# A change to a kernel

A Trainium2 kernel in raw Bass. Each change is traced through the code before it is run; then its result is given, and at the end why.

## The inputs

From the reference program:

~~~python
kernel_name = 'mk_recurrent_d1_jaxref_r8_0c49fc'
~~~

The reference program's inputs, by name, type and shape:

~~~text
L0_attn_x: float32 [2, 512, 512]
L0_attn_wq_a: float32 [192, 512]
L0_attn_q_norm_w: float32 [192]
L0_attn_wq_b: float32 [6144, 192]
L0_attn_wkv_a: float32 [128, 512]
L0_attn_kv_norm_w: float32 [64]
L0_attn_wkv_b: float32 [8192, 64]
L0_attn_wo: float32 [512, 4096]
L0_ffn_W_base: float32 [512, 512]
L0_ffn_b_base: float32 [512]
L0_ffn_W_router: float32 [8, 512]
L0_ffn_lora_A: float32 [8, 16, 512]
L0_ffn_lora_B: float32 [8, 512, 16]
~~~

## The kernel

This version passes the check below.

~~~python
import concourse.bass as bass
from concourse import mybir
from contextlib import ExitStack
f32 = mybir.dt.float32
f32r = mybir.dt.float32r
f16 = mybir.dt.float16
bf16 = mybir.dt.bfloat16
u32 = mybir.dt.uint32
ALU = mybir.AluOpType
ACT = mybir.ActivationFunctionType
AX = mybir.AxisListType
P = 128
B, S, D = 2, 512, 512
NT = B * S // P
KD = D // P
NH, NOPE, ROPE, VD = 32, 128, 64, 128
QL, KL = 192, 64
NE, R = 8, 16
EPS_LN, EPS_RMS = 1e-5, 1e-6
LORA_SCALE = 32.0 / 16.0
NQ = S // P
GT = 2
HP = 2
NP = NH // HP
GP = 2
NI = NP // GP
UPI = GP * B * HP
NU = NI * UPI
SPI = UPI * NQ
NN = NU * NQ
OPI = GP * B
NO = NI * OPI
C1 = QL + KL + ROPE + NE * R + NE
cQ, cC, cK, cH, cL = 0, QL, QL + KL, QL + KL + ROPE, QL + KL + ROPE + NE * R
PS = 1024.0
MASKED = -1e37
CONSTS = 9
wQ = 0
wR = wQ + HP * 256
wK = wR + 2 * HP * ROPE
WAF = wK + HP * KL
wV = 0
wO = wV + HP * KL
WMF = wO + HP * D
def fillers(it, s):
    pair, uu, qt = it * GP + s // 16, (s % 16) // 4, s % 4
    out = []
    if qt == 2 and UPI * it + s // 4 + 3 < NU:
        out.append(("q", UPI * it + s // 4 + 3))
    if uu == 0 and qt == 3 and pair + 1 < NP:
        out.append(("A", pair + 1))
    if s % 8 == 5 and OPI * it + s // 8 >= 1:
        out.append(("OT", OPI * it + s // 8 - 1))
    if s in (4, 5) and it == 0:
        out.append(("HT", s - 4))
    if s in OUT_STEPS:
        out.append(("out", NT * (it - 1) + OUT_STEPS.index(s)) if it else ("ffn", OUT_STEPS.index(s)))
    if s in M_STEPS:
        out.append(("M", GP * it + M_STEPS.index(s)))
    return out
OUT_STEPS = [7, 8, 11, 12, 15, 16, 17, 20]
M_STEPS = [24, 28]
SWAP = [i ^ 1 for i in range(32)]
START = [("A", 0), ("q", 0), ("q", 1), ("q", 2)]
DRAIN = [("OT", NO - 1)] + [("out", NT * (NI - 1) + t) for t in range(NT)]
RING = {}
for _item in START + [i for it in range(NI) for s in range(SPI) for i in fillers(it, s)] + DRAIN:
    RING[_item] = len(RING)
ORDER = list(RING)
DR = {_item: _n + 1 for _n, _item in enumerate(i for i in ORDER if i[0] != "q")}
RPI = sum(len(fillers(1, s)) for s in range(SPI))
DPI = RPI - UPI
def W(it, value, rate):
    return value if isinstance(it, int) else it * rate + (value - rate)
def attention_kernel(nc, x, w1, wb, lbt, wp, qw, kvw, bb, cosq, sinq, cosk, sink, identd, maskd, identbd,
                     iotad, out):
    ctx = ExitStack()
    with ctx:
        def sb(name, shape, dt=f32):
            return ctx.enter_context(nc.sbuf_tensor(name, shape, dt))
        def sem(name):
            return ctx.enter_context(nc.semaphore(name))
        bank = [ctx.enter_context(nc.psum_tensor(f"bank{i}", [P, 512], f32)) for i in range(8)]
        sBank, tBank, oBank, rBank = bank[0:2], bank[2:4], bank[4:6], bank[6:8]
        ident = sb("ident", [P, P])
        identb = sb("identb", [P, P], bf16)
        mask = sb("mask", [P, P], bf16)
        CQ = sb("CQ", [P, S])
        SQ = sb("SQ", [P, S])
        CK = sb("CK", [P, NQ, ROPE])
        SK = sb("SK", [P, NQ, ROPE])
        qwb = sb("qwb", [P, QL])
        kvwb = sb("kvwb", [P, KL])
        kvcol = sb("kvcol", [P, 1])
        kvs = sb("kvs", [P, 1])
        bbb = sb("bbb", [P, D])
        iota = sb("iota", [P, NE])
        lbT = sb("lbT", [P, D])
        kTh, kTl = sb("kTh", [P, B * S], f32r), sb("kTl", [P, B * S], f32r)
        ch, cl = sb("ch", [P, NT, KL], f16), sb("cl", [P, NT, KL], f16)
        R1, R2, R3 = (sb(f"R{i}", [P, B * S], f32r) for i in (1, 2, 3))
        gate = sb("gate", [P, NT, D])
        Wbuf = sb("Wbuf", [P, 2 * (WAF + WMF)])
        WA = [Wbuf[:, i * WAF:(i + 1) * WAF] for i in range(2)]
        WM = [Wbuf[:, 2 * WAF + i * WMF:2 * WAF + (i + 1) * WMF] for i in range(2)]
        with ExitStack() as early:
            wbh, wbl = (early.enter_context(nc.sbuf_tensor(n, [P, KD, D], f32r)) for n in ("wbh", "wbl"))
        acc = sb("acc", [P, NT, D])
        xTh, xTl = sb("xTh", [P, KD, B * S], f32r), sb("xTl", [P, KD, B * S], f32r)
        hwT = sb("hwT", [P, NT, P])
        w1raw = Wbuf[:, 0:KD * C1].rearrange("p (k c) -> p k c", k=KD)
        wbraw = Wbuf[:, KD * D:2 * KD * D].rearrange("p (k c) -> p k c", k=KD)
        QWh = [sb(f"QWh{i}", [P, 2, HP, P], f32r) for i in range(2)]
        QWl = [sb(f"QWl{i}", [P, 2, HP, P], f32r) for i in range(2)]
        q32 = [sb(f"q32_{i}", [P, S]) for i in range(2)]
        qs = [sb(f"qs{i}", [P, S]) for i in range(2)]
        Ph = [sb(f"probsTh{i}", [P, S], f16) for i in range(4)]
        Pl = [sb(f"probsTl{i}", [P, S], f16) for i in range(4)]
        nmax = sb("nmax", [P, 8])
        sums = sb("sums", [P, 4, NQ * HP])
        rinv = sb("rinv", [P, 2, NQ * HP])
        s_x = [sem(f"x{t}") for t in range(NT)]
        s_const, s_kconst, s_wbd = sem("constants_loaded"), sem("latent_constants_loaded"), sem("wb_loaded")
        s_w1d = [sem(f"w1_half{i}_loaded") for i in range(2)]
        s_wa = [sem(f"query_weights{i}_loaded") for i in range(2)]
        s_wm = [sem(f"merge_weights{i}_loaded") for i in range(2)]
        s_w1h, s_w1l, s_wbh, s_wbl = sem("w1_high"), sem("w1_low"), sem("wb_high"), sem("wb_low")
        s_dv, s_sq = sem("vector_chain"), sem("sqrt_done")
        s_rms = sem("rms_done")
        s_varq, s_eps = sem("variance_ready"), sem("eps_set")
        s_xn, s_xt, s_xh, s_xl = sem("xn_ready"), sem("xT_psum"), sem("xT_high"), sem("xT_low")
        s_pr, s_prc = sem("proj_psum"), sem("proj_copied")
        s_id, s_cf, s_qn, s_qd, s_kc, s_ch = (sem("identity_loaded"), sem("latents_normed"), sem("qn_ready"),
                                              sem("qn_doubled"), sem("kc_ready"), sem("latents_high"))
        s_ms = sem("mean_squares_ready")
        s_qk, s_qkh, s_qkl = sem("kcqn_psum"), sem("kcqn_high"), sem("kcqn_low")
        s_pool = sem("gpsimd_chain")
        s_ed, s_ex = sem("router_gap_ready"), sem("router_exp")
        s_hw, s_wt = sem("lora_hidden_ready"), sem("expert_weights_ready")
        s_sig, s_g = sem("sigmoid_ready"), sem("gate_ready")
        s_full, s_drained = sem("filler_psum"), sem("filler_drained")
        s_hi = sem("filler_high")
        s_wrh, s_wr = sem("rope_weights_high"), sem("rope_weights_split")
        s_sw = [sem(f"q_swapped{i}") for i in range(2)]
        s_qc, s_qv, s_qa, s_qh, s_ql = sem("q_copied"), sem("q_sin"), sem("q_roped"), sem("q_high"), sem("q_low")
        s_S, s_max, s_exp = sem("scores"), sem("row_max"), sem("row_exp")
        s_T, s_ph, s_pl = sem("probsT"), sem("probsT_high"), sem("probsT_low")
        s_PV, s_ri, s_o = sem("latent_out"), sem("row_sums_inverted"), sem("latent_out_normed")
        s_acc, s_acc0 = sem("acc_added"), sem("acc_zeroed")
        s_fin, s_fm, s_fx, s_xr, s_out = (sem("attn_out_final"), sem("gated"), sem("residual_added"),
                                          sem("x_reloaded"), sem("stored"))
        def unit_of(n):
            return n // NQ
        start_ctx = ExitStack()
        def st(name, shape, dt=f32):
            return start_ctx.enter_context(nc.sbuf_tensor(name, shape, dt))
        w1h, w1l = st("w1h", [P, KD, C1], f32r), st("w1l", [P, KD, C1], f32r)
        xin = [st(f"xin{i}", [P, D]) for i in range(4)]
        xn = [st(f"xn{i}", [P, D]) for i in range(2)]
        pr = st("pr", [P, NT, C1])
        qn = st("qn", [P, NT, 256])
        kc = st("kc", [P, NT, KL + ROPE])
        eps = st("eps", [P, 1])
        stats = st("stats", [P, NT, 6])
        mv = st("mv", [P, NT, 2])
        rstd = st("rstd", [P, NT])
        ms = st("ms", [P, NT, 2])
        cf = st("cf", [P, NT, KL])
        t2 = st("t2", [P, NT, ROPE])
        top = st("top", [P, NT, 8])
        topi = st("topi", [P, NT, 8], u32)
        idx = st("idx", [P, NT, 2])
        gap = st("gap", [P, NT])
        eg = st("eg", [P, NT])
        p12 = st("p12", [P, 2, NT])
        oh = st("oh", [P, 2, NT, NE])
        kvw_s = st("kvw_s", [P, KL])
        hw = st("hw", [P, NT, NE * R])
        start_ctx.close()
        qh = [sb(f"qh{i}", [P, S], f32r) for i in range(4)]
        ql = [sb(f"ql{i}", [P, S], f32r) for i in range(4)]
        Pr = [sb(f"probs{i}", [P, S]) for i in range(4)]
        osb = [sb(f"osb{i}", [P, NQ, P]) for i in range(2)]
        OTh, OTl = sb("OTh", [P, GP, B * S], f32r), sb("OTl", [P, GP, B * S], f32r)
        Mh, Ml = sb("Mh", [P, GP, D], f32r), sb("Ml", [P, GP, D], f32r)
        block = ctx.enter_context(nc.Block())
        x_t = x.rearrange("b (q p) d -> p (b q) d", p=P)
        out_t = out.rearrange("b (q p) d -> p (b q) d", p=P)
        xres = [Wbuf[:, t * D:(t + 1) * D] for t in range(NT)]
        @block.sync
        def _(sp):
            def load_x(t):
                if t >= 4:
                    sp.wait_ge(s_xn, t - 3)
                sp.dma_start(xin[t % 4][:, :], x_t[:, t, :]).then_inc(s_x[t], 16)
            for t in range(4):
                load_x(t)
            sp.dma_start(CK[:, :, :], cosk).then_inc(s_kconst, 16)
            sp.dma_start(SK[:, :, :], sink).then_inc(s_kconst, 16)
            sp.dma_start(qwb[:, :], qw.partition_broadcast(P)).then_inc(s_kconst, 16)
            sp.dma_start(kvwb[:, :], kvw.partition_broadcast(P)).then_inc(s_kconst, 16)
            sp.dma_start(wbraw, wb).then_inc(s_wbd, 16)
            for t in range(4, NT):
                load_x(t)
            def load(it, p, pair, which):
                if which == 0:
                    sp.dma_start(WA[p % 2], wp[pair, :, 0:WAF]).then_inc(s_wa[p % 2], 16)
                else:
                    sp.dma_start(WM[p % 2], wp[pair, :, WAF:WAF + WMF]).then_inc(s_wm[p % 2], 16)
            sp.wait_ge(s_w1l, 2)
            load(0, 0, 0, 0)
            for dst, src in ((CQ, cosq), (SQ, sinq), (identb, identbd), (mask, maskd), (iota, iotad), (lbT, lbt)):
                sp.dma_start(dst[:], src).then_inc(s_const, 16)
            sp.dma_start(bbb[:, :], bb.partition_broadcast(P)).then_inc(s_const, 16)
            for h in range(HP):
                sp.dma_start(kvcol[h * KL:(h + 1) * KL, :], kvw.rearrange("(c a) -> c a", a=1)).then_inc(s_const, 16)
            load(0, 1, 1, 0)
            sp.wait_ge(s_wbl, KD)
            load(0, 0, 0, 1)
            load(0, 1, 1, 1)
            sp.wait_ge(s_drained, DR["A", 0])
            sp.wait_ge(s_wr, 1)
            load(0, 2, 2, 0)
            def swap(it, u):
                i = u % 2
                sp.wait_ge(s_qc, W(it, u + 1, UPI))
                sp.dma_start(qs[i][KL:P:2, :], q32[i][KL + 1:P:2, :]).then_inc(s_sw[i], 16)
                sp.dma_start(qs[i][KL + 1:P:2, :], q32[i][KL:P:2, :]).then_inc(s_sw[i], 16)
            def step(it, k, s):
                for kind, p in fillers(k, s):
                    if kind == "q":
                        swap(it, p)
                for kind, p in fillers(k, s - 3) if s >= 3 else ():
                    if kind in ("A", "M") and p + 2 < NP:
                        sp.wait_ge(s_drained, W(it, DR[kind, p], DPI))
                        if kind == "A":
                            sp.wait_ge(s_wr, W(it, p + 1, GP))
                        nxt = p + 2 if isinstance(it, int) else sp.snap(it * GP + (p + 2 - GP * k))
                        load(it, p, nxt, 0 if kind == "A" else 1)
            for s in range(SPI):
                step(0, 0, s)
            with sp.Fori(1, NI - 2) as i:
                for s in range(SPI):
                    step(i, 1, s)
            for k in (NI - 2, NI - 1):
                for s in range(SPI):
                    step(k, k, s)
            sp.wait_ge(s_drained, DR["M", NP - 1])
            sp.dma_start(Wbuf[:, :].rearrange("p (t d) -> p t d", t=NT), x_t).then_inc(s_xr, 16)
            for t in range(NT):
                sp.wait_ge(s_fx, t + 1)
                sp.dma_start(out_t[:, t, :], acc[:, t, :]).then_inc(s_out, 16)
            sp.wait_ge(s_out, 16 * NT)
        @block.tensor
        def _(pe):
            pe.wait_ge(s_id, 16)
            three = ((0, 0), (0, 1), (1, 0))
            def x_transposes(t):
                pe.wait_ge(s_xn, t + 1)
                if t >= 2:
                    pe.wait_ge(s_xl, t - 1)
                for k in range(KD):
                    mm = pe.transpose(bank[t % 2][:, k * P:(k + 1) * P], xn[t % 2][:, k * P:(k + 1) * P], ident[:, :])
                mm.then_inc(s_xt, 1)
            def project(t):
                pe.wait_ge(s_xl, t + 1)
                if t >= 2:
                    pe.wait_ge(s_prc, t - 1)
                n, tok = 0, slice(t * P, (t + 1) * P)
                for k in range(KD):
                    if t == 0 and k % 2 == 0:
                        pe.wait_ge(s_w1l, k // 2 + 1)
                    for a, b in three:
                        mm = pe.matmul(bank[2 + t % 2][:, 0:C1], (xTh, xTl)[a][:, k, tok],
                                       (w1h, w1l)[b][:, k, :], start=(n == 0), stop=(n == 3 * KD - 1))
                        n += 1
                mm.then_inc(s_pr, 1)
            def key_query_transposes(t):
                if t % GT == 0:
                    g = t // GT
                    pe.wait_ge(s_kc, g + 1)
                    pe.wait_ge(s_qn, g + 1)
                    pe.wait_ge(s_qd, g + 1)
                if t >= 2:
                    pe.wait_ge(s_qkl, t - 1)
                for j, src in enumerate((kc[:, t, :], qn[:, t, 0:P], qn[:, t, P:2 * P])):
                    mm = pe.transpose(bank[4 + t % 2][:, j * P:(j + 1) * P], src, ident[:, :])
                mm.then_inc(s_qk, 1)
            def ring_slot(it, item):
                r = RING[item]
                if r >= 2:
                    kind, i = ORDER[r - 2]
                    if kind == "q":
                        pe.wait_ge(s_qc, W(it, i + 1, UPI))
                    else:
                        pe.wait_ge(s_drained, W(it, DR[kind, i], DPI))
                return rBank[r % 2]
            def absorb(it, p):
                dst = ring_slot(it, ("A", p))
                pe.wait_ge(s_wa[p % 2], W(it, 16 * (p // 2 + 1), 16 * GP // 2))
                w = WA[p % 2]
                for c in range(2):
                    for h in range(HP):
                        o = (c * HP + h) * KL
                        mm = pe.matmul(dst[:, o:o + KL], w[:, wQ + h * 256 + c * P:wQ + h * 256 + (c + 1) * P],
                                       w[:, wK + h * KL:wK + (h + 1) * KL], start=True, stop=True)
                mm.then_inc(s_full, 1)
            def query(it, u):
                p, b, h = u // 4, (u // 2) % 2, u % 2
                dst = ring_slot(it, ("q", u))
                if u % 4 == 0:
                    pe.wait_ge(s_drained, W(it, DR["A", p], DPI))
                    pe.wait_ge(s_wr, W(it, p + 1, GP))
                h_, l_ = QWh[p % 2], QWl[p % 2]
                cols = slice(b * S, (b + 1) * S)
                work = ((h_, 0, R1), (h_, 0, R2), (l_, 0, R1), (h_, 1, R3), (l_, 1, R3))
                for n, (w, c, r) in enumerate(work):
                    mm = pe.matmul(dst[:, :], w[:, c, h, :], r[:, cols], start=(n == 0), stop=(n == 4))
                mm.then_inc(s_full, 1)
            def merge(it, p):
                dst = ring_slot(it, ("M", p))
                pe.wait_ge(s_wm[p % 2], W(it, 16 * (p // 2 + 1), 16 * GP // 2))
                w = WM[p % 2]
                for h in range(HP):
                    mm = pe.matmul(dst[h * KL:(h + 1) * KL, :], w[:, wV + h * KL:wV + (h + 1) * KL],
                                   w[:, wO + h * D:wO + (h + 1) * D], start=True, stop=True)
                mm.then_inc(s_full, 1)
            def out_transposes(it, ob):
                dst = ring_slot(it, ("OT", ob))
                pe.wait_ge(s_o, W(it, ob + 1, OPI))
                for q in range(NQ):
                    mm = pe.transpose(dst[:, q * P:(q + 1) * P], osb[ob % 2][:, q, :], ident[:, :])
                mm.then_inc(s_full, 1)
            def out_project(it, ot):
                g, t = ot // NT, ot % NT
                dst = ring_slot(it, ("out", ot))
                if t == 0:
                    pe.wait_ge(s_drained, W(it, DR["OT", OPI * (g + 1) - 1], DPI))
                n = 0
                for j in range(GP):
                    for a, b in three:
                        mm = pe.matmul(dst[:, :], (OTh, OTl)[a][:, j, t * P:(t + 1) * P], (Mh, Ml)[b][:, j, :],
                                       start=(n == 0), stop=(n == 3 * GP - 1))
                        n += 1
                mm.then_inc(s_full, 1)
            def lora_transposes(it, g):
                dst = ring_slot(it, ("HT", g))
                pe.wait_ge(s_hw, 1)
                for j in range(4):
                    mm = pe.transpose(dst[:, j * P:(j + 1) * P], hw[:, 4 * g + j, :], ident[:, :])
                mm.then_inc(s_full, 1)
            def linear(it, t):
                dst = ring_slot(it, ("ffn", t))
                if t == 0:
                    pe.wait_ge(s_wbl, KD)
                    pe.wait_ge(s_drained, DR["HT", 1])
                n, tok = 0, slice(t * P, (t + 1) * P)
                for k in range(KD):
                    for a, b in three:
                        pe.matmul(dst[:, :], (xTh, xTl)[a][:, k, tok], (wbh, wbl)[b][:, k, :],
                                  start=(n == 0), stop=False)
                        n += 1
                pe.matmul(dst[:, :], hwT[:, t, :], lbT[:, :], start=False, stop=True).then_inc(s_full, 1)
            fill = {"HT": lora_transposes, "ffn": linear, "A": absorb, "q": query, "M": merge, "OT": out_transposes, "out": out_project}
            def scores(it, n):
                u, qt = unit_of(n), n % NQ
                b = (u // 2) % 2
                if qt == 0:
                    pe.wait_ge(s_ql, W(it, u + 1, UPI))
                w = (qt + 1) * P
                dst = sBank[n % 2]
                for m, (a, k) in enumerate(((qh, kTh), (qh, kTl), (ql, kTh))):
                    pe.matmul(dst[:, 0:w], a[u % 4][:, qt * P:(qt + 1) * P], k[:, b * S:b * S + w],
                              start=(m == 0), stop=False)
                pe.matmul(dst[:, w - P:w], identb[:, :], mask[:, :], start=False, stop=True).then_inc(s_S, 1)
            def transposes(it, n):
                pe.wait_ge(s_exp, W(it, n + 1, SPI))
                if n >= 2:
                    pe.wait_ge(s_pl, W(it, n - 1, SPI))
                for k in range(n % NQ + 1):
                    mm = pe.transpose(tBank[n % 2][:, k * P:(k + 1) * P], Pr[n % 4][:, k * P:(k + 1) * P], ident[:, :])
                mm.then_inc(s_T, 1)
            def times_latents(it, n):
                u, qt = unit_of(n), n % NQ
                b, h, ob = (u // 2) % 2, u % 2, u // 2
                pe.wait_ge(s_pl, W(it, n + 1, SPI))
                if h == 0 and qt == 0 and ob >= 2:
                    pe.wait_ge(s_o, W(it, ob - 1, OPI))
                dst = oBank[ob % 2][:, (qt * HP + h) * KL:(qt * HP + h + 1) * KL]
                m, last = 0, 3 * (qt + 1) - 1
                for k in range(qt + 1):
                    for a, c in ((Ph, ch), (Ph, cl), (Pl, ch)):
                        mm = pe.matmul(dst, a[n % 4][:, k * P:(k + 1) * P], c[:, b * NQ + k, :],
                                       start=(m == 0), stop=(m == last))
                        m += 1
                mm.then_inc(s_PV, 1)
            x_transposes(0)
            for t in range(NT):
                if t + 1 < NT:
                    x_transposes(t + 1)
                project(t)
                if t == 3:
                    key_query_transposes(0)
                    key_query_transposes(1)
                if t == 5:
                    key_query_transposes(2)
                    key_query_transposes(3)
                    absorb(0, 0)
                if t == 6:
                    query(0, 0)
            query(0, 1)
            for t in range(NQ, NT):
                key_query_transposes(t)
            def step(it, k, s):
                n = SPI * k + s
                transposes(it, n)
                if n + 2 < NN:
                    scores(it, n + 2)
                for kind, i in fillers(k, s):
                    fill[kind](it, i)
                if n >= 2:
                    times_latents(it, n - 2)
            pe.wait_ge(s_xl, NT)
            pe.wait_ge(s_prc, NT)
            pe.wait_ge(s_const, 16 * CONSTS)
            pe.wait_ge(s_qkl, NT)
            scores(0, 0)
            scores(0, 1)
            query(0, 2)
            for s in range(SPI):
                step(0, 0, s)
            with pe.Fori(1, NI - 1) as i:
                for s in range(SPI):
                    step(i, 1, s)
            for s in range(SPI):
                step(NI - 1, NI - 1, s)
            times_latents(0, NN - 2)
            times_latents(0, NN - 1)
            for kind, i in DRAIN:
                fill[kind](0, i)
        @block.scalar
        def _(act):
            act.dma_start(ident[:, :], identd).then_inc(s_id, 16)
            for i in range(2):
                act.dma_start(w1raw[:, 2 * i:2 * i + 2, :], w1[:, 2 * i:2 * i + 2, :]).then_inc(s_w1d[i], 16)
            def high_x(t):
                act.wait_ge(s_xt, t + 1)
                act.activation(xTh[:, :, t * P:(t + 1) * P], bank[t % 2][:, :].rearrange("p (k t) -> p k t", k=KD),
                               ACT.Copy).then_inc(s_xh, 1)
            def copy_projection(t):
                act.wait_ge(s_pr, t + 1)
                act.activation(pr[:, t, :], bank[2 + t % 2][:, 0:C1], ACT.Copy).then_inc(s_prc, 1)
            def root(t):
                act.wait_ge(s_varq, t + 1)
                act.activation(rstd[:, t:t + 1], mv[:, t, 1:2], ACT.Sqrt, bias=eps[:, 0:1]).then_inc(s_sq, 1)
            def high_w1(i):
                act.wait_ge(s_w1d[i], 16)
                act.activation(w1h[:, 2 * i:2 * i + 2, :], w1raw[:, 2 * i:2 * i + 2, :], ACT.Copy).then_inc(s_w1h, 1)
            def rms_roots(g):
                act.wait_ge(s_ms, g + 1)
                act.activation(ms[:, g * GT:(g + 1) * GT, :], ms[:, g * GT:(g + 1) * GT, :], ACT.Sqrt).then_inc(s_rms, 1)
            def copies(g):
                ts = slice(g * GT, (g + 1) * GT)
                act.wait_ge(s_cf, g + 1)
                act.activation(ch[:, ts, :], cf[:, ts, :], ACT.Copy).then_inc(s_ch, 1)
                act.wait_ge(s_qn, g + 1)
                act.activation(qn[:, ts, QL:256], qn[:, ts, P:QL], ACT.Copy).then_inc(s_qd, 1)
            def high_kq(t):
                act.wait_ge(s_qk, t + 1)
                src = bank[4 + t % 2]
                for j, dst in enumerate((kTh, R1, R3)):
                    c = act.activation(dst[:, t * P:(t + 1) * P], src[:, j * P:(j + 1) * P], ACT.Copy)
                c.then_inc(s_qkh, 1)
            def high(it, item):
                kind, i = item
                r = RING[item]
                src = rBank[r % 2]
                if kind == "A":
                    act.wait_ge(s_full, W(it, r + 1, RPI))
                    act.activation(QWh[i % 2][:, :, :, 0:KL], src[:, 0:4 * KL].rearrange("p (c h k) -> p c h k", c=2, h=2),
                                   ACT.Copy).then_inc(s_hi, 1)
                if kind == "q":
                    act.wait_ge(s_full, W(it, r + 1, RPI))
                    if i >= 2:
                        act.wait_ge(s_ql, W(it, i - 1, UPI))
                    act.activation(q32[i % 2][:, :], src[:, :], ACT.Copy).then_inc(s_qc, 1)
                if kind == "M":
                    act.wait_ge(s_full, W(it, r + 1, RPI))
                    act.activation(Mh[:, i % GP, :], src[:, :], ACT.Identity, scale=kvs[:, 0:1]).then_inc(s_hi, 1)
                if kind == "OT":
                    act.wait_ge(s_full, W(it, r + 1, RPI))
                    act.activation(OTh[:, (i // B) % GP, (i % B) * S:(i % B + 1) * S], src[:, :], ACT.Copy).then_inc(s_hi, 1)
            def high_rope_weights(it, p):
                act.wait_ge(s_wa[p % 2], W(it, 16 * (p // 2 + 1), 16 * GP // 2))
                if p >= 2:
                    act.wait_ge(s_full, W(it, RING["q", 4 * p - 5] + 1, RPI))
                act.activation(QWh[p % 2][:, :, :, KL:P],
                               WA[p % 2][:, wR:wR + 4 * ROPE].rearrange("p (c h k) -> p c h k", c=2, h=2),
                               ACT.Copy).then_inc(s_wrh, 1)
            def high_query(it, u):
                act.wait_ge(s_qa, W(it, u + 1, UPI))
                if u >= 4:
                    act.wait_ge(s_S, W(it, NQ * (u - 3), SPI))
                act.activation(qh[u % 4][:, :], q32[u % 2][:, :], ACT.Copy).then_inc(s_qh, 1)
            def exps(it, n):
                u, qt = unit_of(n), n % NQ
                w = (qt + 1) * P
                act.wait_ge(s_max, W(it, n + 1, SPI))
                act.activation(Pr[n % 4][:, 0:w], sBank[n % 2][:, 0:w], ACT.Exp, bias=nmax[:, n % 8:n % 8 + 1],
                               scale=1.0, accum_out=sums[:, (u // 2) % 4, qt * HP + u % 2:qt * HP + u % 2 + 1])\
                   .then_inc(s_exp, 1)
            def high_probs(it, n):
                w = (n % NQ + 1) * P
                act.wait_ge(s_T, W(it, n + 1, SPI))
                if n >= 4:
                    act.wait_ge(s_PV, W(it, n - 3, SPI))
                act.activation(Ph[n % 4][:, 0:w], tBank[n % 2][:, 0:w], ACT.Copy, scale=PS).then_inc(s_ph, 1)
            def high_wb(i):
                act.activation(wbh[:, 2 * i:2 * i + 2, :], wbraw[:, 2 * i:2 * i + 2, :], ACT.Copy).then_inc(s_wbh, 1)
            act.wait_ge(s_eps, 1)
            root(0)
            root(1)
            high_w1(0)
            high_x(0)
            high_w1(1)
            for t in range(NT):
                if t + 2 < NT:
                    root(t + 2)
                if t + 1 < NT:
                    high_x(t + 1)
                copy_projection(t)
                if t in (0, 1):
                    act.wait_ge(s_wbd, 16)
                    high_wb(t)
                if t % 2 == 1:
                    rms_roots(t // 2)
                if t in (2, 4, 6):
                    copies(t // 2 - 1)
                if t in (3, 5):
                    high_kq(t - 3)
                    high_kq(t - 2)
                if t == 5:
                    high_rope_weights(0, 0)
                    high(0, ("A", 0))
            copies(3)
            high_query(0, 0)
            high_kq(4)
            high_kq(5)
            high_kq(6)
            high_kq(7)
            high_query(0, 1)
            act.wait_ge(s_ed, 1)
            act.activation(eg[:, :], gap[:, :], ACT.Exp).then_inc(s_ex, 1)
            def step(it, k, s):
                n = SPI * k + s
                high_probs(it, n)
                for kind, i in fillers(k, s):
                    if kind == "A":
                        high_rope_weights(it, i)
                for item in fillers(k, s - 1) if s else ():
                    if item[0] != "q":
                        high(it, item)
                if n + 2 < NN:
                    exps(it, n + 2)
                for item in fillers(k, s):
                    if item[0] == "q":
                        high(it, item)
                if s % 4 == 3 and UPI * k + s // 4 + 2 < NU:
                    high_query(it, UPI * k + s // 4 + 2)
            exps(0, 0)
            exps(0, 1)
            for s in range(SPI):
                step(0, 0, s)
            with act.Fori(1, NI - 1) as i:
                for s in range(SPI):
                    step(i, 1, s)
            for s in range(SPI):
                step(NI - 1, NI - 1, s)
            high(0, DRAIN[0])
            for t in range(NT):
                if t >= 4:
                    act.wait_ge(s_g, t - 3)
                act.activation(Pr[t % 4][:, :], gate[:, t, :], ACT.Sigmoid).then_inc(s_sig, 1)
        @block.gpsimd
        def _(pool):
            chain = [0]
            def link(ins):
                chain[0] += 1
                ins.then_inc(s_pool, 1)
                pool.wait_ge(s_pool, chain[0])
            def rope_weights(it, p):
                pool.wait_ge(s_wrh, W(it, p + 1, GP))
                raw = WA[p % 2][:, wR:wR + 4 * ROPE].rearrange("p (c h k) -> p c h k", c=2, h=2)
                hi, lo = QWh[p % 2][:, :, :, KL:P], QWl[p % 2][:, :, :, KL:P]
                pool.tensor_tensor(lo, raw, hi.bitcast(f32), ALU.subtract).then_inc(s_wr, 1)
            def rope(it, u):
                i = u % 2
                pool.wait_ge(s_ql, W(it, u, UPI))
                if u % 4 == 3 and u // 4 + 1 < NP:
                    pool.wait_ge(s_wr, W(it, (u + 1) // 4 + 1, GP))
                pool.wait_ge(s_sw[i], W(it, 32 * ((u - 3) // 2 + 1), 32 * UPI // 2))
                pool.tensor_tensor(q32[i][KL:P, :], q32[i][KL:P, :], CQ[KL:P, :], ALU.mult)
                pool.tensor_tensor(qs[i][KL:P, :], qs[i][KL:P, :], SQ[KL:P, :], ALU.mult).then_inc(s_qv, 1)
                pool.wait_ge(s_qv, W(it, u + 1, UPI))
                pool.tensor_tensor(q32[i][KL:P, :], q32[i][KL:P, :], qs[i][KL:P, :], ALU.add).then_inc(s_qa, 1)
                low_query(it, u)
            def keys(g):
                ts, qs_ = slice(g * GT, (g + 1) * GT), slice(g * GT % NQ, g * GT % NQ + GT)
                pool.wait_ge(s_prc, (g + 1) * GT)
                xk = pr[:, ts, cK:cK + ROPE]
                xe = xk.rearrange("p t (j a) -> p t j a", a=2)
                se = SK[:, qs_, :].rearrange("p t (j a) -> p t j a", a=2)
                te = t2[:, ts, :].rearrange("p t (j a) -> p t j a", a=2)
                pool.tensor_tensor(kc[:, ts, KL:], xk, CK[:, qs_, :], ALU.mult)
                pool.tensor_tensor(te[:, :, :, 0], xe[:, :, :, 1], se[:, :, :, 0], ALU.mult)
                link(pool.tensor_tensor(te[:, :, :, 1], xe[:, :, :, 0], se[:, :, :, 1], ALU.mult))
                pool.tensor_tensor(kc[:, ts, KL:], kc[:, ts, KL:], t2[:, ts, :], ALU.add)
                pool.wait_ge(s_cf, g + 1)
                pool.tensor_tensor(kc[:, ts, 0:KL], cf[:, ts, :], kvw_s[:, :].unsqueeze(1).to_broadcast([P, GT, KL]),
                                   ALU.mult).then_inc(s_kc, 1)
                pool.wait_ge(s_ch, g + 1)
                link(pool.tensor_tensor(cl[:, ts, :], cf[:, ts, :], ch[:, ts, :], ALU.subtract))
            def low_query(it, u):
                pool.wait_ge(s_qh, W(it, u + 1, UPI))
                pool.tensor_tensor(ql[u % 4][:, :], q32[u % 2][:, :], qh[u % 4][:, :].bitcast(f32), ALU.subtract)\
                    .then_inc(s_ql, 1)
            def finish_rope(u):
                i = u % 2
                if u == 2:
                    pool.wait_ge(s_hw, 1)
                pool.wait_ge(s_qc, u + 1)
                pool.tensor_tensor(qs[i][KL:P, :], qs[i][KL:P, :], SQ[KL:P, :], ALU.mult).then_inc(s_qv, 1)
                pool.wait_ge(s_qv, u + 1)
                pool.tensor_tensor(q32[i][KL:P, :], q32[i][KL:P, :], qs[i][KL:P, :], ALU.add).then_inc(s_qa, 1)
                low_query(0, u)
            pool.memset(eps[:, :], EPS_LN).then_inc(s_eps, 1)
            pool.wait_ge(s_kconst, 16 * 4)
            link(pool.tensor_scalar(kvw_s[:, :], kvwb[:, :], float(NOPE + ROPE) ** -0.5, 1.0, ALU.mult, ALU.mult))
            for t in range(NT - 1):
                if t in (0, 1, 3, 5):
                    k = (0, 1, 3, 5).index(t)
                    pool.wait_ge(s_wbh, k // 2 + 1)
                    pool.tensor_tensor(wbl[:, k, :], wbraw[:, k, :], wbh[:, k, :].bitcast(f32), ALU.subtract)\
                        .then_inc(s_wbl, 1)
                if t in (2, 4, 6):
                    keys(t // 2 - 1)
            rope_weights(0, 0)
            finish_rope(0)
            keys(3)
            finish_rope(1)
            pool.wait_ge(s_wt, 1)
            pool.tensor_tensor(hw[:, :, :].rearrange("p t (e r) -> p (t e) r", e=NE),
                               pr[:, :, cH:cH + NE * R].rearrange("p t (e r) -> p t e r", e=NE),
                               oh[:, 0, :, :].unsqueeze(3).to_broadcast([P, NT, NE, R]), ALU.mult).then_inc(s_hw, 1)
            finish_rope(2)
            def step(it, k, s):
                for kind, i in fillers(k, s):
                    if kind == "A":
                        rope_weights(it, i)
                for kind, i in fillers(k, s - 1) if s else ():
                    if kind == "q":
                        rope(it, i)
            for s in range(SPI):
                step(0, 0, s)
            pool.wait_ge(s_full, RING["ffn", NT - 1] + 1)
            pool.memset(acc[:, :, :], 0.0).then_inc(s_acc0, 1)
            with pool.Fori(1, NI - 1) as i:
                for s in range(SPI):
                    step(i, 1, s)
            for s in range(SPI):
                step(NI - 1, NI - 1, s)
            for t in range(NT):
                pool.wait_ge(s_sig, t + 1)
                pool.tensor_tensor(gate[:, t, :], gate[:, t, :], Pr[t % 4][:, :], ALU.mult).then_inc(s_g, 1)
            for t in range(NT):
                if t == 0:
                    pool.wait_ge(s_xr, 16)
                pool.wait_ge(s_fm, t + 1)
                pool.tensor_tensor(acc[:, t, :], acc[:, t, :], xres[t], ALU.add).then_inc(s_fx, 1)
        @block.vector
        def _(dve):
            chain = [0]
            def link(ins):
                chain[0] += 1
                ins.then_inc(s_dv, 1)
                dve.wait_ge(s_dv, chain[0])
            def variance(t):
                dve.wait_ge(s_x[t], 16)
                link(dve.bn_stats(stats[:, t, :], xin[t % 4][:, :]))
                dve.bn_aggr(mv[:, t, :], stats[:, t, :]).then_inc(s_varq, 1)
            def normalise(t):
                dve.wait_ge(s_sq, t + 1)
                link(dve.reciprocal(rstd[:, t:t + 1], rstd[:, t:t + 1]))
                if t >= 2:
                    dve.wait_ge(s_xt, t - 1)
                dve.tensor_scalar(xn[t % 2][:, :], xin[t % 4][:, :], mv[:, t, 0:1], rstd[:, t:t + 1],
                                  ALU.subtract, ALU.mult).then_inc(s_xn, 1)
            def low_x(t):
                dve.wait_ge(s_xh, t + 1)
                tok = slice(t * P, (t + 1) * P)
                dve.tensor_tensor(xTl[:, :, tok], bank[t % 2][:, :].rearrange("p (k t) -> p k t", k=KD),
                                  xTh[:, :, tok].bitcast(f32), ALU.subtract).then_inc(s_xl, 1)
            def squares(t):
                dve.wait_ge(s_prc, t + 1)
                dve.tensor_tensor_reduce(qn[:, t, 0:QL], pr[:, t, cQ:cQ + QL], pr[:, t, cQ:cQ + QL], 1.0 / QL, EPS_RMS,
                                         ALU.mult, ALU.add, ms[:, t, 0:1])
                ins = dve.tensor_tensor_reduce(cf[:, t, :], pr[:, t, cC:cC + KL], pr[:, t, cC:cC + KL], 1.0 / KL, EPS_RMS,
                                               ALU.mult, ALU.add, ms[:, t, 1:2])
                if t % GT == GT - 1:
                    ins.then_inc(s_ms, 1)
            def latents(g):
                ts = slice(g * GT, (g + 1) * GT)
                dve.wait_ge(s_rms, g + 1)
                link(dve.reciprocal(ms[:, ts, :], ms[:, ts, :]))
                for t in range(g * GT, (g + 1) * GT):
                    ins = dve.tensor_scalar(cf[:, t, :], pr[:, t, cC:cC + KL], ms[:, t, 1:2], None, ALU.mult)
                ins.then_inc(s_cf, 1)
                for t in range(g * GT, (g + 1) * GT):
                    ins = dve.scalar_tensor_tensor(out=qn[:, t, 0:QL], in0=pr[:, t, cQ:cQ + QL], scalar=ms[:, t, 0:1],
                                                   in1=qwb[:, :], op0=ALU.mult, op1=ALU.mult)
                ins.then_inc(s_qn, 1)
            def low_w1(i):
                dve.wait_ge(s_w1h, i + 1)
                dve.tensor_tensor(w1l[:, 2 * i:2 * i + 2, :], w1raw[:, 2 * i:2 * i + 2, :],
                                  w1h[:, 2 * i:2 * i + 2, :].bitcast(f32), ALU.subtract).then_inc(s_w1l, 1)
            def low_kq(t):
                dve.wait_ge(s_qkh, t + 1)
                src = bank[4 + t % 2]
                c = slice(t * P, (t + 1) * P)
                dve.tensor_tensor(kTl[:, c], src[:, 0:P], kTh[:, c].bitcast(f32), ALU.subtract)
                dve.tensor_tensor(R2[:, c], src[:, P:2 * P], R1[:, c].bitcast(f32), ALU.subtract)
                dve.tensor_tensor(R3[KL:P, c], src[KL:P, 2 * P:3 * P], R3[KL:P, c].bitcast(f32), ALU.subtract)\
                   .then_inc(s_qkl, 1)
            def drain(it, item):
                kind, i = item
                r = RING[item]
                src = rBank[r % 2]
                if kind == "A":
                    dve.wait_ge(s_hi, W(it, HI[item] + 1, HPI))
                    dst = QWh[i % 2][:, :, :, 0:KL]
                    dve.tensor_tensor(QWl[i % 2][:, :, :, 0:KL], src[:, 0:4 * KL].rearrange("p (c h k) -> p c h k", c=2, h=2),
                                      dst.bitcast(f32), ALU.subtract).then_inc(s_drained, 1)
                if kind == "M":
                    dve.wait_ge(s_hi, W(it, HI[item] + 1, HPI))
                    dve.scalar_tensor_tensor(out=Ml[:, i % GP, :], in0=src[:, :], scalar=kvs[:, 0:1],
                                             in1=Mh[:, i % GP, :].bitcast(f32), op0=ALU.mult, op1=ALU.subtract)\
                       .then_inc(s_drained, 1)
                if kind == "OT":
                    dve.wait_ge(s_hi, W(it, HI[item] + 1, HPI))
                    j, c = (i // B) % GP, slice((i % B) * S, (i % B + 1) * S)
                    dve.tensor_tensor(OTl[:, j, c], src[:, :], OTh[:, j, c].bitcast(f32), ALU.subtract)\
                       .then_inc(s_drained, 1)
                if kind == "HT":
                    dve.wait_ge(s_full, r + 1)
                    dve.tensor_copy(hwT[:, 4 * i:4 * i + 4, :], src[:, :].rearrange("p (t c) -> p t c", t=4))\
                       .then_inc(s_drained, 1)
                if kind == "ffn":
                    dve.wait_ge(s_full, r + 1)
                    dve.tensor_tensor(gate[:, i, :], src[:, :], bbb[:, :], ALU.add).then_inc(s_drained, 1)
                if kind == "out":
                    t = i % NT
                    dve.wait_ge(s_full, W(it, r + 1, RPI))
                    if i == 0 or not isinstance(it, int):
                        dve.wait_ge(s_acc0, 1)
                    ins = dve.tensor_tensor(acc[:, t, :], acc[:, t, :], src[:, :], ALU.add)
                    ins.then_inc(s_drained, 1)
                    if i >= NT * (NI - 1):
                        dve.wait_ge(s_drained, DR[item])
                        dve.wait_ge(s_g, t + 1)
                        dve.tensor_tensor(acc[:, t, :], acc[:, t, :], gate[:, t, :], ALU.mult).then_inc(s_fm, 1)
            def first_rope(u):
                i, src = u % 2, rBank[RING["q", u] % 2]
                dve.wait_ge(s_full, RING["q", u] + 1)
                if u >= 2:
                    dve.wait_ge(s_ql, u - 1)
                dve.stream_shuffle(qs[i][KL:P, :], src[KL:P, :], SWAP)
                dve.tensor_tensor(q32[i][:, :], src[:, :], CQ[:, :], ALU.mult).then_inc(s_qc, 1)
            variance(0)
            variance(1)
            normalise(0)
            normalise(1)
            low_w1(0)
            low_x(0)
            low_w1(1)
            variance(2)
            for t in range(NT):
                if t + 2 < NT:
                    normalise(t + 2)
                if t + 3 < NT:
                    variance(t + 3)
                if t + 1 < NT:
                    low_x(t + 1)
                if t == 0:
                    dve.wait_ge(s_kconst, 16 * 4)
                if t in (2, 4, 6):
                    latents(t // 2 - 1)
                squares(t)
                dve.max(top[:, t, :], pr[:, t, cL:cL + NE])
                if t in (3, 5):
                    low_kq(t - 3)
                    low_kq(t - 2)
                if t == 5:
                    drain(0, START[0])
                if t == 6:
                    dve.wait_ge(s_const, 16 * CONSTS)
                    first_rope(0)
            latents(3)
            low_kq(4)
            low_kq(5)
            dve.tensor_tensor(gap[:, :], top[:, :, 1], top[:, :, 0], ALU.subtract).then_inc(s_ed, 1)
            for t in range(NT):
                ins = dve.max_index(topi[:, t, :], top[:, t, :], pr[:, t, cL:cL + NE])
            link(ins)
            first_rope(1)
            low_kq(6)
            low_kq(7)
            dve.tensor_scalar(kvs[:, :], kvcol[:, :], 1.0 / PS, None, ALU.mult)
            link(dve.tensor_copy(idx[:, :, :], topi[:, :, 0:2]))
            row = iota[:, :].unsqueeze(1).to_broadcast([P, NT, NE])
            for j in range(2):
                dve.tensor_tensor(oh[:, j, :, :], row, idx[:, :, j:j + 1].to_broadcast([P, NT, NE]), ALU.is_equal)
            dve.wait_ge(s_ex, 1)
            link(dve.tensor_scalar(p12[:, 1, :], eg[:, :], 1.0, 1.0 / LORA_SCALE, ALU.add, ALU.mult))
            link(dve.reciprocal(p12[:, 0, :], p12[:, 1, :]))
            link(dve.tensor_tensor(p12[:, 1, :], eg[:, :], p12[:, 0, :], ALU.mult))
            for j in range(2):
                ins = dve.tensor_tensor(oh[:, j, :, :], oh[:, j, :, :],
                                        p12[:, j, :].unsqueeze(2).to_broadcast([P, NT, NE]), ALU.mult)
            link(ins)
            dve.tensor_tensor(oh[:, 0, :, :], oh[:, 0, :, :], oh[:, 1, :, :], ALU.add).then_inc(s_wt, 1)
            def row_max(it, n):
                w = (n % NQ + 1) * P
                dve.wait_ge(s_S, W(it, n + 1, SPI))
                dve.tensor_reduce(nmax[:, n % 8:n % 8 + 1], sBank[n % 2][:, 0:w], AX.X, ALU.max, negate=True)\
                   .then_inc(s_max, 1)
            def low_probs(it, n):
                w = (n % NQ + 1) * P
                dve.wait_ge(s_ph, W(it, n + 1, SPI))
                dve.scalar_tensor_tensor(out=Pl[n % 4][:, 0:w], in0=tBank[n % 2][:, 0:w], scalar=PS,
                                         in1=Ph[n % 4][:, 0:w], op0=ALU.mult, op1=ALU.subtract).then_inc(s_pl, 1)
            def normalise_block(it, ob):
                dve.wait_ge(s_PV, W(it, NQ * HP * (ob + 1), SPI))
                dve.reciprocal(rinv[:, ob % 2, :], sums[:, ob % 4, :]).then_inc(s_ri, 1)
                dve.wait_ge(s_ri, W(it, ob + 1, OPI))
                dve.tensor_tensor(osb[ob % 2][:, :, :].rearrange("p q (h c) -> p (q h) c", h=HP),
                                  oBank[ob % 2][:, :].rearrange("p (m c) -> p m c", c=KL),
                                  rinv[:, ob % 2, :].unsqueeze(2).to_broadcast([P, NQ * HP, KL]), ALU.mult)\
                   .then_inc(s_o, 1)
            def step(it, k, s):
                n = SPI * k + s
                if n + 2 < NN:
                    row_max(it, n + 2)
                for item in fillers(k, s - 1) if s else ():
                    drain(it, item)
                low_probs(it, n)
                if s % 8 == 3 and n > 8:
                    normalise_block(it, OPI * k + s // 8 - 1)
            row_max(0, 0)
            row_max(0, 1)
            first_rope(2)
            for s in range(SPI):
                step(0, 0, s)
            with dve.Fori(1, NI - 1) as i:
                for s in range(SPI):
                    step(i, 1, s)
            for s in range(SPI):
                step(NI - 1, NI - 1, s)
            normalise_block(0, NO - 1)
            for item in DRAIN:
                drain(0, item)
HI = {}
for _item in RING:
    if _item[0] in ("A", "M", "OT"):
        HI[_item] = len(HI)
HPI = 2 * GP + OPI
_OUTS = [((B, S, D), "float32")]
def _tables():
    import numpy as np
    freqs = (1.0 / 10000.0 ** (np.arange(0, ROPE, 2, dtype=np.float32) / np.float32(ROPE))).astype(np.float32)
    ang = np.outer(np.arange(S, dtype=np.float32), freqs).astype(np.float32)
    cos, sin = np.cos(ang).astype(np.float32), np.sin(ang).astype(np.float32)
    c2 = np.repeat(cos, 2, axis=1)
    s2 = np.stack([-sin, sin], axis=-1).reshape(S, ROPE)
    scale = np.float32(float(NOPE + ROPE) ** -0.5)
    cosq = np.concatenate([np.ones((KL, S), np.float32), c2.T], axis=0)
    sinq = np.concatenate([np.zeros((KL, S), np.float32), s2.T], axis=0)
    cosk = (c2 * scale).reshape(NQ, P, ROPE).transpose(1, 0, 2)
    sink = (s2 * scale).reshape(NQ, P, ROPE).transpose(1, 0, 2)
    mask = np.triu(np.full((P, P), MASKED, np.float32), 1)
    return cosq, sinq, cosk, sink, np.eye(P, dtype=np.float32), mask, np.tile(np.arange(NE, dtype=np.float32), (P, 1))
def kernel(**inputs):
    import numpy as np
    import ml_dtypes
    import concourse.bacc as _bacc
    from concourse.bass_utils import run_bass_kernel_spmd as _run
    a = {k.replace("L0_attn_", "").replace("L0_ffn_", ""): np.asarray(v) for k, v in inputs.items()}
    def by_rows(w):
        return w.reshape(KD, P, -1).transpose(1, 0, 2)
    w1 = by_rows(np.concatenate([a["wq_a"].T, a["wkv_a"].T, a["lora_A"].reshape(NE * R, D).T, a["W_router"].T], axis=1))
    wb = by_rows(a["W_base"].T)
    lbt = a["lora_B"].transpose(0, 2, 1).reshape(NE * R, D)
    wqb = a["wq_b"].reshape(NP, HP, NOPE + ROPE, QL)
    nope = wqb[:, :, :NOPE, :].transpose(0, 2, 1, 3)
    nope = np.concatenate([nope, nope[..., P:QL]], axis=-1).reshape(NP, P, HP * 256)
    rope = wqb[:, :, NOPE:, :].transpose(0, 3, 1, 2)
    rope = np.stack([rope[:, 0:P], np.concatenate([rope[:, P:QL], rope[:, P:QL]], axis=1)], axis=2)
    rope = rope.reshape(NP, P, 2 * HP * ROPE)
    wkv = a["wkv_b"].reshape(NP, HP, 2, P, KL).transpose(0, 3, 2, 1, 4).reshape(NP, P, 2 * HP * KL)
    wo = a["wo"].T.reshape(NP, HP, VD, D).transpose(0, 2, 1, 3).reshape(NP, P, HP * D)
    wp = np.concatenate([nope, rope, wkv, wo], axis=-1)
    cosq, sinq, cosk, sink, ident, mask, iota = _tables()
    arrays_in = [a["x"], w1, wb, lbt, wp, a["q_norm_w"], a["kv_norm_w"], a["b_base"], cosq, sinq, cosk, sink,
                 ident, mask.astype(ml_dtypes.bfloat16), ident.astype(ml_dtypes.bfloat16), iota]
    names = ["x", "w1", "wb", "lbt", "wp", "qw", "kvw", "bb", "cosq", "sinq", "cosk", "sink", "ident", "mask",
             "identb", "iota"]
    nc = _bacc.Bacc("TRN2", target_bir_lowering=False, num_devices=1)
    arrays, args = {}, []
    for name, v in zip(names, arrays_in):
        v = np.ascontiguousarray(v)
        arrays[f"in_{name}"] = v
        args.append(nc.dram_tensor(f"in_{name}", v.shape, mybir.dt.from_np(v.dtype), kind="ExternalInput").ap())
    args.append(nc.dram_tensor("out_0", _OUTS[0][0], f32, kind="ExternalOutput").ap())
    attention_kernel(nc, *args)
    r = _run(nc, [arrays], core_ids=[0])
    return r.results[0]["out_0"]
~~~

## The check

Each version is built for the chip and then run in the instruction-level simulator with its race detector on. The run must end, and the outputs must be finite and agree with the reference within bounds. A version can fail by a data race, a semaphore race, a deadlock, NaN or inf, wrong values, a read of memory that it has not written, or a refusal by the build. The simulator fills memory that was never written with NaN and refuses most reads of bytes that still belong to an earlier tile.

## Change 1, to the kernel above

~~~diff
--- before.py
+++ after.py
@@ -402,10 +402,11 @@
                 if t == 3:
                     key_query_transposes(0)
                     key_query_transposes(1)
+                if t == 4:
+                    absorb(0, 0)
                 if t == 5:
                     key_query_transposes(2)
                     key_query_transposes(3)
-                    absorb(0, 0)
                 if t == 6:
                     query(0, 0)
             query(0, 1)
@@ -528,22 +529,23 @@
                     root(t + 2)
                 if t + 1 < NT:
                     high_x(t + 1)
+                if t in (2, 4, 6):
+                    rms_roots(t // 2 - 1)
+                if t in (4, 6):
+                    high_kq(t - 4)
+                    high_kq(t - 3)
                 copy_projection(t)
                 if t in (0, 1):
                     act.wait_ge(s_wbd, 16)
                     high_wb(t)
-                if t % 2 == 1:
-                    rms_roots(t // 2)
                 if t in (2, 4, 6):
                     copies(t // 2 - 1)
-                if t in (3, 5):
-                    high_kq(t - 3)
-                    high_kq(t - 2)
-                if t == 5:
+                if t == 4:
                     high_rope_weights(0, 0)
                     high(0, ("A", 0))
+            rms_roots(3)
+            high_query(0, 0)
             copies(3)
-            high_query(0, 0)
             high_kq(4)
             high_kq(5)
             high_kq(6)
@@ -632,7 +634,6 @@
                 pool.tensor_tensor(qs[i][KL:P, :], qs[i][KL:P, :], SQ[KL:P, :], ALU.mult).then_inc(s_qv, 1)
                 pool.wait_ge(s_qv, u + 1)
                 pool.tensor_tensor(q32[i][KL:P, :], q32[i][KL:P, :], qs[i][KL:P, :], ALU.add).then_inc(s_qa, 1)
-                low_query(0, u)
             pool.memset(eps[:, :], EPS_LN).then_inc(s_eps, 1)
             pool.wait_ge(s_kconst, 16 * 4)
             link(pool.tensor_scalar(kvw_s[:, :], kvwb[:, :], float(NOPE + ROPE) ** -0.5, 1.0, ALU.mult, ALU.mult))
@@ -644,15 +645,19 @@
                         .then_inc(s_wbl, 1)
                 if t in (2, 4, 6):
                     keys(t // 2 - 1)
-            rope_weights(0, 0)
+                if t == 4:
+                    rope_weights(0, 0)
             finish_rope(0)
             keys(3)
+            low_query(0, 0)
             finish_rope(1)
+            low_query(0, 1)
             pool.wait_ge(s_wt, 1)
             pool.tensor_tensor(hw[:, :, :].rearrange("p t (e r) -> p (t e) r", e=NE),
                                pr[:, :, cH:cH + NE * R].rearrange("p t (e r) -> p t e r", e=NE),
                                oh[:, 0, :, :].unsqueeze(3).to_broadcast([P, NT, NE, R]), ALU.mult).then_inc(s_hw, 1)
             finish_rope(2)
+            low_query(0, 2)
             def step(it, k, s):
                 for kind, i in fillers(k, s):
                     if kind == "A":
@@ -794,12 +799,12 @@
                     dve.wait_ge(s_kconst, 16 * 4)
                 if t in (2, 4, 6):
                     latents(t // 2 - 1)
+                if t in (4, 6):
+                    low_kq(t - 4)
+                    low_kq(t - 3)
                 squares(t)
                 dve.max(top[:, t, :], pr[:, t, cL:cL + NE])
-                if t in (3, 5):
-                    low_kq(t - 3)
-                    low_kq(t - 2)
-                if t == 5:
+                if t == 4:
                     drain(0, START[0])
                 if t == 6:
                     dve.wait_ge(s_const, 16 * CONSTS)
~~~

### Trace

1. The diff in order:
- PE: `absorb(0, 0)` moves from t=5 to t=4 (bank[6], `s_wa`, `s_full`).
- ACT: `rms_roots(0..2)` move to t=2, 4, 6, before `copy_projection`; `high_kq(0..3)` move from t=3, 5 to t=4, 6 (kTh, R1, R3, `s_qkh`); `high_rope_weights(0, 0)` and `high(0, ("A", 0))` move from t=5 to t=4.
- ACT tail: `rms_roots(3)` comes after the loop and `high_query(0, 0)` before `copies(3)`.
- Pool: `low_query` leaves `finish_rope` and is called separately (for u=0, after `keys(3)`); `rope_weights(0, 0)` moves into t=4.
- DVE: `low_kq(0..3)` move from t=3, 5 to t=4, 6, before `squares` (kTl, R2, R3, `s_qkl`); `drain(0, START[0])` moves from t=5 to t=4 (`s_drained`).

2. Absorb at t=4. RING["A",0]=0, so `ring_slot` waits for nothing and gives bank[6]; `s_full` becomes 1. It waits `s_wa[0] >= 16`, and that load needs only `sp.wait_ge(s_w1l, 2)`. `high` waits `s_full >= 1` and the drain waits `s_hi >= 1`. RING["q",0]=1 still follows, so the counts hold.

3. Could rms_roots stall? At ACT t=2, `rms_roots(0)` needs `s_ms >= 1`, given by `squares(1)` at DVE t=1. At t=4, `s_ms >= 2` comes from `squares(3)` at DVE t=3; at t=6, `s_ms >= 3` from `squares(5)`. After the loop, `s_ms >= 4` comes from `squares(7)`, which needs `s_prc >= 8`, already issued. DVE's `latents(3)` follows `squares(7)`. No cycle.

4. Iteration t=4 across engines. ACT `high_kq(0)`, `high_kq(1)` need `s_qk >= 1, 2`; PE issues those transposes at t=3, after `s_kc >= 1`, `s_qn >= 1` and `s_qd >= 1`, all from t=2 work. DVE then does `low_kq(0)`, `low_kq(1)` on `s_qkh`, `squares(4)`, and the drain on `s_hi >= 1`. ACT reaches `high` after `copies(1)`, which needs `s_cf >= 2` and `s_qn >= 2` from `latents(1)`, earlier on DVE. Pool reaches `rope_weights` after `keys(1)` and waits `s_wrh >= 1`. Everything proceeds.

5. Bank[4] and bank[5]. `key_query_transposes(2)` at PE t=5 waits `s_qkl >= 1` and `key_query_transposes(3)` waits `s_qkl >= 2`. Each low_kq waits for its high_kq, so both readers of the bank have finished.

6. Who now orders `query(0, 0)` behind R1, R2 and R3? It runs at PE t=6 with u=0, b=0, `cols = slice(0, 512)`, hence token blocks 0 to 3. Its waits are `s_drained >= DR["A", 0]` (1) and `s_wr >= 1`; there is no `s_qkl` wait in `query`.
Before the change, DVE ran `low_kq(2)`, `low_kq(3)` at t=5 and only then `drain(0, START[0])`. Its `s_drained` increment followed all four low_kq in VectorE's strict FIFO, and each low_kq had waited for its high_kq. That one wait covered columns 0 to 511.

7. Does the cover survive? Now the drain sits in DVE t=4, behind `low_kq(0)` and `low_kq(1)` only. `low_kq(2)` and `low_kq(3)` run at DVE t=6, after `low_x(7)` and `latents(2)`. So `s_drained = 1` covers columns 0 to 255 at most.

8. Could another PE wait close columns 256 to 511? PE waits before the query:
- `key_query_transposes(3)`: `s_qkl >= 2`, meaning `low_kq(0)` and `low_kq(1)`.
- `x_transposes(7)`: `s_xn >= 8` and `s_xl >= 6`, from `normalise(7)` at DVE t=5 and `low_x(5)` at t=4.
- `project(6)`: `s_xl >= 7`, from `low_x(6)` at DVE t=5, and `s_prc >= 5`, from ACT t=4.
- `s_wr >= 1`: Pool t=4, behind ACT t=4 work.
None reaches DVE t=6 or ACT t=6. `high_kq(2)` is issued at ACT t=6, after `high_x(7)`, which itself needs `x_transposes(7)`. PE goes from that transpose through `project(6)` into the query while ACT writes R1 and R3 and DVE writes R2 and R3[KL:]. The architecture overview in the Trainium skill says engines run in parallel and synchronise only through semaphores. The matmuls over R1, R2, R3 columns 256 to 511 therefore race with the writes.

9. `query(0, 1)` also has b=0. It follows `project(7)`, which waits `s_xl >= 8`; `low_x(7)` still precedes `low_kq(2)` on DVE. Its ring wait is again `s_drained >= 1`. Same hole. `query(0, 2)` has b=1 and is closed by `pe.wait_ge(s_qkl, NT)`.

10. Tail. `high_query(0, 0)` needs `s_qa >= 1` from `finish_rope(0)`, which needs `s_qc >= 1` from DVE t=6 and Pool past `keys(2)`, whose `s_ch >= 3` comes from ACT t=6. Pool `keys(3)` then needs `s_ch >= 4` from `copies(3)`, next on ACT. `low_query(0, 0)` waits `s_qh >= 1`, already issued. `low_query(0, 1)` waits `s_qh >= 2`, behind `high_kq(7)`, which needs `s_kc >= 4` from `keys(3)`, already passed. `first_rope(2)` waits `s_ql >= 1`. No deadlock.

11. The split low_query. `rope` keeps its own `low_query(it, u)` call, and the three calls for u=0, 1, 2 remain in order, so `s_ql` still reaches 3. `wbl` k=3 at Pool t=5 now sits behind `rope_weights`, which needs WA[0] and `s_wrh`, neither dependent on `s_wbl`. Clean.

12. Weighing. The certain fault is the missing order between `query(0, 0)` and `high_kq(2)`, `high_kq(3)`, `low_kq(2)`, `low_kq(3)`. If the query wins the timing, it reads R columns never written, which would show as an unwritten read or NaN. `project(6)` issues twelve matmuls first, which gives the writers some time, so that is only possible; the absence of order holds on every schedule. The forecast is a data race on R1, R2 and R3.

Verdict before the run: it fails with a data race (chance of passing: 4 in 100).

### Result

The version read memory that it had not written, or went out of bounds.

~~~text
RuntimeError: Attempt to read data for sbuf tensor R2 (id: 25) accessed memory that's partially uninitialized
~~~

## Trying a fix

Steps 6 to 8 found this fault. The partially uninitialized R2 is the operand of `(h_, 0, R2)` in `query(0, 0)`: `s_drained >= 1` now covers only `low_kq(0)` and `low_kq(1)`, columns 0 to 255 of 0 to 511. PE needs `s_qkl >= 4` before that query.

~~~diff
--- before.py
+++ after.py
@@ -409,4 +409,5 @@
                     key_query_transposes(3)
                 if t == 6:
+                    pe.wait_ge(s_qkl, NQ)
                     query(0, 0)
             query(0, 1)
~~~

Four counts of `s_qkl` place all writes to R1, R2 and R3 in columns 0 to 511 before both b=0 queries. The new risk is a cycle: `low_kq(3)` at DVE t=6 needs `high_x(7)`, `rms_roots(2)` and `high_kq(3)`, fed by transposes PE issued earlier, so none appears. `high_query(0, 0)` overwrites w1h's bytes only after `copy_projection(7)`, hence after `project(7)`. A hidden race remains possible but unlikely. Chance of passing: 92 in 100.

The patched version failed with a data race.

~~~text
RaceCondition: Serialization hazard (Pool instruction with Q7 core 0 reading SBUF partitions 64-79 then Pool instruction with Q7 core 4 reading SBUF partitions 64-79): the earlier instruction is Pool instruction #32 and engine Pool is only synchronized with Pool instructions through #31 when the current instruction issues; two Q7 cores both reading, or both writing, the same 16 SBUF partitions at the same time can corrupt data and hang the Pool engine (seen on trn2 hardware). Make the Pool engine wait for the earlier instruction's completion before it issues the current one.
Earlier instruction:
I-3885 :  PL TensorTensor wait:S[q_sin]>=1 out=[dt.float32@q32_0_set+32768:[[512, 64], [1, 512]]] in=[dt.float32@q32_0_set+32768:[[512, 64], [1, 512]], dt.float32@qs0_set+32768:[[512, 64], [1, 512]]] op=AluOpType.add  update:S[q_roped]++1
Current instruction:
[cut]
~~~

### A second try, on top of the first

The first fault is gone: the R2 read no longer appears, and a fault it hid now shows. Pool #32 is the add of `finish_rope(0)`, starting at partition 64, so Q7 core 0 takes 64-79; an instruction starting at partition 0 gives them to core 4. The current instruction is cut; likely it is the first multiply of `keys(3)`. Taking `low_query(0, u)` out of `finish_rope` removed the `s_qh` wait, which followed `s_qa`; `s_prc` in `keys` does not follow the add. The same slip follows: `low_query(0, 0)` now stands after the closing `link` of `keys(3)`, and `finish_rope(1)` starts at 64 after waiting only for `s_qc`. Each change of start partition needs completion: `s_qa >= 1` before `keys(3)`, `s_ql >= 1` before `finish_rope(1)`.

~~~diff
--- before.py
+++ after.py
@@ -650,6 +650,8 @@
                     rope_weights(0, 0)
             finish_rope(0)
+            pool.wait_ge(s_qa, 1)
             keys(3)
             low_query(0, 0)
+            pool.wait_ge(s_ql, 1)
             finish_rope(1)
             low_query(0, 1)
~~~

Both new waits count instructions Pool has already issued, so neither can form a cycle, and later increments come behind them. The other switches are covered: `link` in `keys(2)` precedes `finish_rope(0)`, `s_qh` precedes `low_query(0, 1)`, `low_query(0, 2)` and the `low_query` in `rope`, `s_hw` precedes `finish_rope(2)`, and `rope` waits for `s_ql` and, where `rope_weights` stands before it, for `s_wr`. An unseen race elsewhere in the reordered start is the remaining risk. Chance of passing: 93 in 100.

The patched version passed the check.

The passing run confirms that both orders close the reported faults; the patched version was not run on a chip. The patch cures them and keeps the moves to t=4. Under it `query(0, 0)` waits for the t=6 `low_kq` work, `keys(3)` for the whole add, and `finish_rope(1)` for `low_query(0, 0)`. That `keys(3)` held the refused instruction stays an inference, and no run tested the `s_ql` wait alone.

## Why change 1 failed

Two rules decide the case. The architecture overview of the Trainium skill has engines run in parallel, ordered only by semaphores, so a wait vouches only for what stands before its increment. Before the change, `drain(0, START[0])` behind all four `low_kq` on VectorE's queue protected `query(0, 0)`.

On Pool, program order does not order the eight Q7 cores, as the Trainium skill's GPSIMD engine reference says. The cores are counted from the operand's start partition, so instructions that start at 0 and at 64 give the same 16 partitions to different cores, and where both read or both write them, a wait for completion or an explicit drain has to keep the two apart. Before the change, `low_query(0, 0)` supplied that wait between the add and `keys(3)`, and the `link` that closes `keys(3)` covered every earlier Pool instruction before `finish_rope(1)`.

On a chip the same matmuls could take stale R2 and R3 and spoil batch 0's queries (not run).

The trace in hindsight. Steps 6 to 9 reached the first cause; step 12 chose the wrong class. It wrote that "`project(6)` issues twelve matmuls first, which gives the writers some time", and so ranked the unwritten read as merely possible, without weighing the writers' own queue, parts of which steps 7 and 8 had followed.

The printed code shows that queue. `low_kq(2)` at DVE t=6 comes after `low_x(7)` and `latents(2)`. The latter waits `s_rms >= 3` from `rms_roots(2)`, which ACT issues after `high_x(7)`, itself waiting for `x_transposes(7)`. Then `low_kq(2)` still needs `s_qkh >= 3`. All of this starts only once PE has reached t=6, against twelve matmuls of `project(6)` ahead of the query. With no earlier writer of those columns, a query that wins finds unwritten bytes, which the simulator refuses at the read.

Step 11 missed the second fault. It checked the split `low_query` by its count, "`s_ql` still reaches 3", and ended with "Clean." It did not ask which Pool instructions had become neighbours, nor at which partition each starts. Step 10 followed the same tail for deadlock alone.

Step 2's "needs only" is too strong: on the SP queue the load also sits behind `load_x(7)`, which waits `s_xn >= 4`; `normalise(3)` at DVE t=1 meets that, so nothing follows from it. Step 9's hole at `query(0, 1)` is closed in the patched version by the same wait.

To carry over. When an instruction whose semaphore also vouches for earlier work on its queue moves ahead of part of that work, list what each waiter still reads or overwrites. If the unordered bytes have no earlier writer, compare both queues' remaining work before choosing a race over an unwritten read. When a Pool call moves, check each new pair of neighbours that share partitions for differing start partitions, and find the completion wait between them.
